# A change to a kernel

A Trainium2 kernel in raw Bass. Each change is traced through the code before it is run; then its result is given, and at the end why.

## The inputs

From the reference program:

~~~python
kernel_name = 'mk_gps_d2_gnn_r8_ed2c9f'
~~~

The reference program's inputs, by name, type and shape:

~~~text
x: float32 [1250, 512]
src: int32 [40000]
dst: int32 [40000]
L0_gnn_gamma: float32 [3, 512]
L0_gnn_beta: float32 [3, 512]
L0_gnn_W: float32 [3, 512, 512]
L0_gnn_b: float32 [3, 512]
L0_mix_Wqkv: float32 [512, 1536]
L0_mix_Wout: float32 [512, 512]
L0_mix_bout: float32 [512]
L0_ffn_gate_w: float32 [16, 512]
L0_ffn_re_w1: float32 [16, 512, 256]
L0_ffn_re_b1: float32 [16, 256]
L0_ffn_re_w2: float32 [16, 256, 512]
L0_ffn_re_b2: float32 [16, 512]
L0_ffn_se_w1: float32 [2, 512, 256]
L0_ffn_se_b1: float32 [2, 256]
L0_ffn_se_w2: float32 [2, 256, 512]
L0_ffn_se_b2: float32 [2, 512]
L1_gnn_W1: float32 [512, 1024]
L1_gnn_a_src1: float32 [4, 256]
L1_gnn_a_dst1: float32 [4, 256]
L1_gnn_b1: float32 [1024]
L1_gnn_W2: float32 [1024, 1024]
L1_gnn_a_src2: float32 [4, 256]
L1_gnn_a_dst2: float32 [4, 256]
L1_gnn_b2: float32 [1024]
L1_gnn_Wfc: float32 [1024, 512]
L1_gnn_bfc: float32 [512]
L1_mix_Wqkv: float32 [1536, 512]
L1_mix_temperature: float32 [8, 1, 1]
L1_mix_Wproj: float32 [512, 512]
L1_mix_bproj: float32 [512]
L1_ffn_gate_w: float32 [512, 16]
L1_ffn_gate_b: float32 [16]
L1_ffn_shared_w1: float32 [512, 768]
L1_ffn_shared_b1: float32 [768]
L1_ffn_shared_w2: float32 [384, 512]
L1_ffn_shared_b2: float32 [512]
L1_ffn_shared_act: float32 [5]
L1_ffn_expert_w1: float32 [16, 512, 768]
L1_ffn_expert_b1: float32 [16, 768]
L1_ffn_expert_w2: float32 [16, 384, 512]
L1_ffn_expert_b2: float32 [16, 512]
L1_ffn_expert_act: float32 [16, 5]
~~~

## The kernel

This version passes the check below. Parts that the changes do not touch are left out, as marked.

~~~python
from contextlib import ExitStack
import concourse.bass as bass
import numpy as np
from concourse import mybir
from concourse.alu_op_type import AluOpType as ALU
ACT = mybir.ActivationFunctionType
AX_X = mybir.AxisListType.X
F32 = mybir.dt.float32
F16 = mybir.dt.float16
BF16 = mybir.dt.bfloat16
I32 = mybir.dt.int32
U16 = mybir.dt.uint16
P = 128
NODES = 1250
TS = 125
NT = NODES // TS
D = 512
KT = D // P
# ... lines 19 to 26 left out
NE = 16
ROW = 532
RING_EXPERTS = 3
def most_pairs(kind):
# ... lines 31 to 33 left out
HEADS = 4
HC = 256
class Arena:
    def __init__(self, whole, start, end):
        self.whole, self.at, self.end = whole, start, end
    def take(self, words, parts=P):
        a = self.at
        self.at += words
        assert self.at <= self.end, (self.at, self.end)
        return self.whole[0:parts, a:a + words]
# ... lines 44 to 48 left out
    def sem(name):
        taken.append(nc.alloc_semaphore(name=f"{name}_{stage}"))
        return taken[-1]
# ... lines 52 to 59 left out
def bcast_mid(ap, n):
    return ap.unsqueeze(1).to_broadcast([ap.shape[0], n, ap.shape[1]])
# ... lines 62 to 65 left out
        sem = stage_semaphores(nc, ctx)
# ... lines 67 to 96 left out
def stage_layernorm(nc, st, ar, kept=None):
# ... lines 98 to 103 left out
        sem = stage_semaphores(nc, ctx)
# ... lines 105 to 145 left out
def stage_mix(nc, st, ar, wqkv, wout, bout, temperature=None):
# ... lines 147 to 165 left out
    with ExitStack() as ctx:
        sem = stage_semaphores(nc, ctx)
# ... lines 168 to 183 left out
        def _(sp):
# ... lines 185 to 193 left out
            else:
                wv = wqkv.rearrange("(k p) n -> p k n", p=P)
                for j in (1, 2, 0):
                    sp.dma_start(w3[:, :, j * D:(j + 1) * D], wv[:, :, j * D:(j + 1) * D]).then_inc(w_loaded, 16)
# ... lines 198 to 200 left out
            sp.dma_start(brow, bout.unsqueeze(0).to_broadcast([TS, D])).then_inc(b_loaded, 16)
        @block.gpsimd
        def _(pool):
            pool.wait_ge(b_loaded, 16)
            pool.tensor_tensor(st.res3, st.res3, bcast_mid(brow, NT), ALU.add).then_inc(res_biased, 1)
        @block.tensor
        def _(pe):
# ... lines 208 to 219 left out
            def kv_pair(t):
# ... lines 221 to 224 left out
                for p in range(PAIRS):
                    at = (p % 2) * (P + 1)
# ... lines 227 to 304 left out
        def _(dve):
            dve.memset(vals[:, :, :, P:P + 1], 1.0).then_inc(ones_set, 1)
            lows = 0
            for n, (what, i) in enumerate(products):
# ... lines 309 to 333 left out
                if what == "q" and i == 0:
# ... lines 335 to 342 left out
                    for p in range(PAIRS):
                        at = (p % 2) * (P + 1)
                        part = kv_bank[p // 2][:, at:at + P + 1]
                        if relu:
                            dve.scalar_tensor_tensor(out=kv[:, p, :], in0=part[:, 0:P], scalar=temp[:, p:p + 1],
                                                     in1=st.blockmask, op0=ALU.mult, op1=ALU.mult).then_inc(kv_masked, 1)
                        else:
                            dve.tensor_tensor(kv[:, p, :], part[:, 0:P], st.blockmask, ALU.mult).then_inc(kv_masked, 1)
                        dve.tensor_scalar(ks[:, p, :], st.blockmask, part[:, P:P + 1], None,
                                          ALU.mult).then_inc(kv_masked, 1)
            for n, (p, c) in enumerate(pc):
# ... lines 354 to 364 left out
                dve.tensor_tensor(ot[:, p, c0:c0 + cn], st.bank[2 * (n % 2)][:, 0:cn], part,
                                  ALU.mult).then_inc(o_ready, 1)
# ... lines 367 to 372 left out
    return eng.value_load(cell, min_val=0, max_val=top)
def stage_adjacency(nc, st, ar, src, dst):
# ... lines 375 to 380 left out
    ends = ar.take(2 * 3).rearrange("p (m j) -> p m j", m=2)
# ... lines 382 to 396 left out
    with ExitStack() as ctx:
        sem = stage_semaphores(nc, ctx)
# ... lines 399 to 429 left out
        def _(dve):
# ... lines 431 to 436 left out
            for m, op in enumerate((ALU.min, ALU.max)):
                dve.tensor_reduce(ends[:, m, 0:FULL], nodes[:, 1, 0:FULL, :], AX_X, op).then_inc(step, 1)
# ... lines 439 to 441 left out
            for m in range(2):
                for j in range(3):
                    r = P if j < FULL else REST
                    dve.tensor_scalar(ends10[0:r, m, j, :], st.ones[0:r, 0:NT], ends[0:r, m, j:j + 1], None,
                                      ALU.mult).then_inc(ends_ready, 1)
# ... lines 447 to 456 left out
            dve.scalar_tensor_tensor(out=least, in0=least, scalar=tile_hi, in1=most,
                                     op0=ALU.is_lt, op1=ALU.mult).then_inc(step, 1)
            dve.wait_ge(step, 10)
            dve.tensor_reduce(hit, least.rearrange("p (g u) -> p g u", u=GROUP), AX_X, ALU.max).then_inc(step, 1)
            dve.wait_ge(step, 11)
            dve.scalar_tensor_tensor(out=cand[:, 0, :], in0=hit, scalar=-BIG, in1=group_no,
                                     op0=ALU.mult, op1=ALU.add).then_inc(step, 1)
            dve.scalar_tensor_tensor(out=cand[:, 1, :], in0=group_no, scalar=1.0, in1=hit,
                                     op0=ALU.add, op1=ALU.mult).then_inc(step, 1)
            dve.wait_ge(step, 13)
            dve.tensor_reduce(bound_f[:, 0:1], cand[:, 0, :], AX_X, ALU.min).then_inc(step, 1)
            dve.tensor_reduce(bound_f[:, 1:2], cand[:, 1, :], AX_X, ALU.max).then_inc(step, 1)
            dve.wait_ge(step, 15)
            dve.tensor_scalar(hit[:, 0:1], bound_f[:, 0:1], 0.0, BIG, ALU.is_lt, ALU.mult).then_inc(step, 1)
# ... lines 471 to 570 left out
def stage_graph(nc, st, ar, gamma, beta, weights, bias):
# ... lines 572 to 586 left out
    X = st.turned
    fc = [(f, c) for f in range(KT) for c in range(3)]
    with ExitStack() as ctx:
        sem = stage_semaphores(nc, ctx)
# ... lines 591 to 601 left out
        def _(sp):
# ... lines 603 to 607 left out
            with sp.Fori(1, LAYERS) as i:
                sp.wait_ge(w_used, i)
                sp.dma_start(w, wv[bass.ds(i, 1)].rearrange("a p k n -> (a p) k n")).then_inc(w_loaded, 16)
        @block.vector
        def _(dve):
# ... lines 613 to 618 left out
            for c in range(3):
# ... lines 620 to 622 left out
                dve.tensor_tensor(diag[:, 0:k * TS].rearrange("p (k n) -> p k n", k=k),
                                  bcast_mid(st.ident[0:TS, 0:TS], k),
                                  bcast_last(dst_norm[:, 4 * c:4 * c + k], TS), ALU.mult).then_inc(diag_ready, 1)
# ... lines 626 to 636 left out
            with dve.Fori(0, LAYERS) as i:
# ... lines 638 to 645 left out
                dve.tensor_tensor(scale, scale, par[:, 0, bass.ds(i * KT, KT)], ALU.mult).then_inc(fold, 1)
                dve.wait_ge(fold, i * 4 + 2)
                dve.tensor_tensor(shift, moments[:, :, 0], scale, ALU.mult).then_inc(fold, 1)
                dve.wait_ge(fold, i * 4 + 3)
                dve.tensor_tensor(shift, par[:, 1, bass.ds(i * KT, KT)], shift, ALU.subtract).then_inc(fold, 1)
                dve.wait_ge(fold, i * 4 + 4)
                for k in range(KT):
                    dve.tensor_scalar(X[:, k, :], X[:, k, :], scale[:, k:k + 1], shift[:, k:k + 1],
                                      ALU.mult, ALU.add).then_inc(x_ready, 1)
                for n, (f, c) in enumerate(fc):
# ... lines 656 to 659 left out
                    dve.tensor_tensor(agg[:, n % 4, 0:cn], st.bank[4 + n % 4][:, 0:cn], dst_row[:, c0:c0 + cn],
                                      ALU.mult).then_inc(agg_scaled, 1)
# ... lines 662 to 710 left out
        def _(act):
# ... lines 712 to 716 left out
            with act.Fori(0, LAYERS) as i:
                act.wait_ge(out_placed, (i + 1) * 12)
                act.nop().then_inc(own_free, 1)
                act.copy(own_bias, par[:, 2, bass.ds(i * KT, KT)]).then_inc(own_set, 1)
# ... lines 721 to 732 left out
    with ExitStack() as ctx:
# ... lines 734 to 736 left out
        def _(dve):
            for s in range(NT):
                part = st.counts[:, s, s * TS:(s + 1) * TS]
                dve.tensor_tensor(part, part, st.ident[0:TS, 0:TS], ALU.add).then_inc(looped, 1)
            dve.wait_ge(looped, NT)
# ... lines 742 to 764 stand in the diff
    rt.act5 = ar.take(total * 5) if kind.swiglu else None
    rt.clamps = ar.take(total * 4) if kind.swiglu else None
# ... lines 767 to 779 stand in the diff
    combine, bias1, act5, clamps = rt.combine, rt.bias1, rt.act5, rt.clamps
    w1, w2 = rt.shared_w1, rt.shared_w2
    comb = combine.rearrange("p (t e) -> p t e", t=NT)
    gw_rows = ar.take(D, NE)
# ... lines 784 to 788 left out
    comb_t = ar.take(NODES, total)
# ... lines 790 to 795 left out
    SLOTS, MAX_PAIRS = kind.slots, rt.most_pairs
# ... lines 797 to 800 left out
    step_no, ended = ar.take(2 * MAX_PAIRS, TS), ar.take(2 * MAX_PAIRS * NE, TS)
    ended = ended.rearrange("p (g e) -> p g e", e=NE)
    expert_f, even = ar.take(2 * MAX_PAIRS, TS), ar.take(MAX_PAIRS, TS)
    pairs_f = ar.take(1, TS)
    lap = ar.take(2 * MAX_PAIRS, TS)
# ... lines 806 to 826 left out
    with ExitStack() as ctx:
        sem = stage_semaphores(nc, ctx)
# ... lines 829 to 835 left out
        w1_loaded, w2_loaded = [sem(f"w1_loaded{n}") for n in range(kind.shared)], sem("w2_loaded")
# ... lines 837 to 840 left out
        down_ready, down_added = sem("down_ready"), sem("down_added")
        block = ctx.enter_context(nc.Block())
        @block.sync
        def _(sp):
            if kind.gate_b:
                sp.dma_start(gw, ins[kind.gate_w].rearrange("(k p) e -> p k e", p=P)).then_inc(gw_loaded, 16)
                sp.dma_start(gb, ins[kind.gate_b].unsqueeze(0).to_broadcast([TS, NE])).then_inc(gb_loaded, 16)
                sp.dma_start(act5[:, 0:NE * 5].rearrange("p (o x) -> p o x", o=1),
                             ins[kind.act].rearrange("e a -> (e a)").unsqueeze(0).unsqueeze(0)
                             .to_broadcast([P, 1, NE * 5])).then_inc(act_loaded, 16)
                sp.dma_start(act5[:, NE * 5:],
                             ins[kind.sact].unsqueeze(0).to_broadcast([P, 5])).then_inc(act_loaded, 16)
            else:
                sp.dma_start(gw_rows, ins[kind.gate_w]).then_inc(gw_loaded, 16)
            sp.dma_start(b1_rows[0:NE * per, :], ins[kind.b1].rearrange("e (f n) -> (e f) n", n=brow_w)).then_inc(b_loaded, 16)
            sb1 = ins[kind.sb1].rearrange("(f n) -> f n", n=brow_w) if SW else ins[kind.sb1].rearrange("e (f n) -> (e f) n", n=brow_w)
            sp.dma_start(b1_rows[NE * per:NB, :], sb1).then_inc(b_loaded, 16)
            s1 = [ins[kind.sw1]] if SW else [ins[kind.sw1][n] for n in range(kind.shared)]
            s2 = [ins[kind.sw2]] if SW else [ins[kind.sw2][n] for n in range(kind.shared)]
            for n in range(kind.shared):
                sp.dma_start(w1[n], s1[n].rearrange("(k p) n -> p k n", p=P)).then_inc(w1_loaded[n], 16)
            for n in range(kind.shared):
                sp.dma_start(w2[n], s2[n].rearrange("(k p) n -> p k n", p=P)).then_inc(w2_loaded, 16)
# ... lines 864 to 869 stand in the diff
            for out, by in ((levels, SLOTS), (step_no, 1), (even, 2)):
                pool.iota(out, pattern=[[by, out.shape[1]]], base=0, channel_multiplier=0,
                          allow_small_or_imprecise_dtypes=True).then_inc(iotas_ready, 1)
            pool.iota(rt.rows[:, :, D], pattern=[[TS, NT]], base=1, channel_multiplier=1,
# ... lines 874 to 877 left out
            for k in range(kind.top):
                for t in range(NT):
                    pool.indirect_dma_start(
                        out=rt.routed, out_offset=bass.IndirectOffsetOnAxis(
                            ap=rt.place[:, k, t:t + 1].bitcast(mybir.dt.uint32), axis=0),
                        in_=rt.rows[:, t, :], in_offset=None).then_inc(rt.scattered, 16)
        @block.tensor
        def _(pe):
# ... lines 886 to 910 left out
            for m, (n, c, f) in enumerate(units):
                c0, cn = CHUNKS[c]
                pe.wait_ge(w1_loaded[n], 16)
# ... lines 914 to 929 left out
            for t in range(NT):
                c, at = t // 4, (t % 4) * TS
                last = pe.transpose(st.bank[1 + c][0:total, at:at + TS], comb[:, t, :], st.ident[0:TS, 0:TS])
            last.then_inc(comb_turned, 1)
            pe.wait_ge(w2_loaded, 16 * (kind.shared + 2))
# ... lines 935 to 937 left out
            for t in range(NT):
                pe.wait_ge(hid_ready, NU - F * (2 - t // 4))
                if t >= len(DOWN):
                    pe.wait_ge(down_added, t - len(DOWN) + 1)
# ... lines 942 to 1000 left out
        def find_places(dve):
            done = [0]
            def link(ins):
                done[0] += 1
                ins.then_inc(chain, 1)
                dve.wait_ge(chain, done[0])
# ... lines 1007 to 1015 left out
            ends, other = steps, ends_a
            for by in (1, 2, 4, 8):
                link(dve.tensor_copy(other[:, 0:by], ends[:, 0:by]))
                link(dve.tensor_tensor(other[:, by:], ends[:, by:], ends[:, 0:NE - by], ALU.add))
                ends, other = other, (ends_b if other is ends_a else ends_a)
            link(dve.tensor_tensor(base, ends, steps, ALU.subtract))
            link(dve.tensor_scalar(base, base, float(SLOTS), None, ALU.mult))
            link(dve.tensor_tensor(place_f, within, run[:, 0:NT, :], ALU.add))
            dve.nop().then_inc(counts_used, 1)
            link(dve.tensor_tensor(place_f, place_f, bcast_mid(base, NT), ALU.add))
            for k in range(kind.top):
                link(dve.scalar_tensor_tensor(out=pick, in0=rank, scalar=float(k), in1=place_f,
                                              op0=ALU.is_equal, op1=ALU.mult))
                link(dve.tensor_reduce(slot_f[:, k, :], pick, AX_X, ALU.add))
            link(dve.tensor_copy(rt.place, slot_f))
            link(dve.tensor_copy(rt.rows[:, :, D + 1:D + 1 + NE], comb[:, :, 0:NE]))
            dve.nop().then_inc(slots_known, 1)
            link(dve.tensor_tensor(ended, bcast_last(step_no, NE), bcast_mid(ends, 2 * MAX_PAIRS), ALU.is_ge))
            link(dve.tensor_reduce(expert_f, ended, AX_X, ALU.add))
            link(dve.tensor_scalar(expert_f, expert_f, float(NE - 1), None, ALU.min))
            link(dve.tensor_copy(rt.expert_of, expert_f))
# ... lines 1037 to 1043 stand in the diff
            link(dve.tensor_reduce(pairs_f, even, AX_X, ALU.add))
            link(dve.tensor_scalar(pairs_f, pairs_f, -1.0, None, ALU.add))
            link(dve.tensor_copy(rt.pairs, pairs_f))
        @block.vector
        def _(dve):
            if SW:
# ... lines 1050 to 1052 left out
                dve.scalar_tensor_tensor(out=exps, in0=raw, scalar=-1.0, in1=raw,
                                         op0=ALU.mult, op1=ALU.min).then_inc(clamp_step, 1)
# ... lines 1055 to 1058 left out
                dve.tensor_scalar(both[:, 0], both[:, 1], -1.0, None, ALU.mult).then_inc(clamp_step, 1)
# ... lines 1060 to 1066 left out
            if kind.gate_b:
                dve.tensor_tensor(logits, lg, bcast_mid(gb, NT), ALU.add).then_inc(soft, 1)
# ... lines 1069 to 1071 left out
            dve.tensor_reduce(top1, logits, AX_X, ALU.max).then_inc(step, 1)
# ... lines 1073 to 1075 left out
            dve.tensor_reduce(total_p, probs, AX_X, ALU.add).then_inc(step, 1)
# ... lines 1077 to 1079 left out
            dve.tensor_tensor(probs, probs, bcast_last(total_p, NE), ALU.mult).then_inc(step, 1)
# ... lines 1081 to 1087 left out
            dve.tensor_tensor(equal, equal, tri, ALU.mult).then_inc(step, 1)
# ... lines 1089 to 1091 left out
            dve.tensor_reduce(rank, above, AX_X, ALU.add).then_inc(step, 1)
            dve.wait_ge(step, 10)
            dve.tensor_scalar(mask, rank, float(kind.top), None, ALU.is_lt).then_inc(mask_ready, 1)
            dve.tensor_scalar(picked, rank, float(kind.top), None, ALU.is_lt).then_inc(soft, 1)
            if SW:
                dve.wait_ge(soft, 2)
                dve.tensor_tensor(picked, picked, probs, ALU.mult).then_inc(soft, 1)
                dve.wait_ge(soft, 3)
            else:
                dve.tensor_reduce(top1, probs, AX_X, ALU.max).then_inc(soft, 1)
# ... lines 1102 to 1104 left out
                dve.tensor_tensor(picked, picked, logits, ALU.mult).then_inc(soft, 1)
                dve.wait_ge(soft, 6)
            dve.tensor_reduce(total_p, picked, AX_X, ALU.add).then_inc(step, 1)
# ... lines 1108 to 1110 left out
            dve.tensor_tensor(comb[:, :, 0:NE], picked, bcast_last(total_p, NE), ALU.mult).then_inc(comb_ready, 1)
            dve.wait_ge(comb_ready, 1)
            find_places(dve)
            if SW:
# ... lines 1115 to 1117 left out
                own = act5[:, NE * 5:]
# ... lines 1119 to 1124 left out
                def mix(m):
# ... lines 1126 to 1129 left out
                    dve.scalar_tensor_tensor(out=S, in0=G, scalar=own[:, 1:2], in1=S,
                                             op0=ALU.mult, op1=ALU.mult).then_inc(mixed, 1)
                    dve.wait_ge(mixed, m + 1)
                    dve.wait_ge(up_clipped, m + 1)
                    dve.scalar_tensor_tensor(out=hid[n][:, f, c0:c0 + cn], in0=U, scalar=own[:, 2:3], in1=S,
                                             op0=ALU.add, op1=ALU.mult).then_inc(hid_ready, 1)
# ... lines 1136 to 1140 left out
            for t in range(NT):
                dve.wait_ge(down_ready, t + 1)
                dve.scalar_tensor_tensor(out=st.res3[:, t, :], in0=st.bank[DOWN[t % len(DOWN)]][0:TS, :],
                                         scalar=kind.shared_weight, in1=st.res3[:, t, :],
                                         op0=ALU.mult, op1=ALU.add).then_inc(down_added, 1)
def stage_attention(nc, st, ar, ins):
    slots_w = ar.take(5 * NT * ONCOL, TS)
    st.slots = slots_w.rearrange("p (s t d) -> p s t d", s=5, t=NT)
    region = ar.take(2 * NT * (NODES // 2))
    rows = ar.take(4 * NODES)
    st.turned = rows.rearrange("p (k n) -> p k n", k=KT)
    spare = ar.take(2 * NODES)
    st.brow = ar.take(HEADS * HC, TS)
    diag = ar.take(8 * TS, TS).rearrange("p (b n) -> p b n", b=2)
    small = [ar.take(NT * HEADS, TS).rearrange("p (t h) -> p t h", t=NT) for _ in range(6)]
    st.top_own, st.top_all, st.top_col, st.top_diag = (
        ar.take(HEADS, TS), ar.take(HEADS, TS), ar.take(1, HEADS), ar.take(HEADS, HEADS))
# ... lines 1158 to 1162 left out
def region_views(region):
    w = region[:, 0:8 * HEADS * HC]
    at = 8 * HEADS * HC
# ... lines 1166 to 1172 left out
def stage_project(nc, st, region, spare, small, weight, a_src, a_dst, bias, layer):
# ... lines 1174 to 1178 left out
    with ExitStack() as ctx:
        sem = stage_semaphores(nc, ctx)
# ... lines 1181 to 1185 left out
        def _(sp):
            sp.dma_start(w, weight.rearrange("(k p) n -> p k n", p=P)).then_inc(w_loaded, 16)
            for i, a in enumerate((a_src, a_dst)):
                sp.dma_start(a_rows[:, i].rearrange("p h c -> p (h c)"),
                             a.rearrange("h c -> (h c)").unsqueeze(0).to_broadcast([TS, HEADS * HC])).then_inc(a_loaded, 16)
            sp.dma_start(st.brow, bias.unsqueeze(0).to_broadcast([TS, HEADS * HC])).then_inc(bias_loaded, 16)
            sp.wait_ge(bias_loaded, 16)
        @block.gpsimd
        def _(pool):
            if layer == 0:
                pool.memset(st.slots[:, :, :, HC:ONCOL], 1.0).then_inc(ones_set, 1)
# ... lines 1197 to 1256 left out
def stage_attend(nc, st, region, rows, spare, diag, small):
# ... lines 1258 to 1267 left out
    with ExitStack() as ctx:
        sem = stage_semaphores(nc, ctx)
# ... lines 1270 to 1278 left out
        def _(dve):
            dve.tensor_reduce(top_own, score_src.rearrange("p t h -> p h t"), AX_X, ALU.max).then_inc(tops_reduced, 1)
            dve.wait_ge(tops_turned, 1)
            dve.tensor_reduce(st.top_col, st.bank[6][0:HEADS, 0:TS], AX_X, ALU.max).then_inc(top_found, 1)
            dve.wait_ge(top_found, 1)
            dve.tensor_scalar(st.top_diag, st.ident[0:HEADS, 0:HEADS], st.top_col, None, ALU.mult).then_inc(top_found, 1)
# ... lines 1285 to 1287 left out
            dve.tensor_tensor(by_target, score_dst, bcast_mid(top_all, NT), ALU.add).then_inc(shift, 1)
            dve.tensor_tensor(minus_one, score_src, bcast_mid(top_all, NT), ALU.subtract).then_inc(shift, 1)
            dve.wait_ge(shift, 2)
            dve.tensor_scalar(by_target, by_target, 0.0, -0.8, ALU.max, ALU.mult).then_inc(shift, 1)
            dve.wait_ge(factors_ready, 3)
            dve.tensor_scalar(minus_one, by_one, -1.0, None, ALU.mult).then_inc(minus_ready, 1)
            def spread(head, c):
# ... lines 1295 to 1298 left out
                dve.tensor_tensor(diag[:, n % 2, 0:k * TS].rearrange("p (k n) -> p k n", k=k),
                                  bcast_mid(st.ident[0:TS, 0:TS], k),
                                  bcast_last(by_target[:, 4 * c:4 * c + k, head], TS),
                                  ALU.mult).then_inc(diag_ready, 1)
            def weigh(u, s):
# ... lines 1304 to 1307 left out
                dve.scalar_tensor_tensor(out=prob[:, u % 2, s, :], in0=excess[:, n % EXCESS, :],
                                         scalar=by_one[:, s, head:head + 1], in1=st.counts16[:, s, d0:d0 + HALF],
                                         op0=ALU.add, op1=ALU.mult).then_inc(prob_ready, 1)
            def output(u, j):
# ... lines 1312 to 1318 left out
                dve.scalar_tensor_tensor(out=st.slots[:, head, t, 0:HC], in0=bank[0:TS, 0:HC],
                                         scalar=inv[:, n % 2:n % 2 + 1],
                                         in1=st.brow[:, head * HC:(head + 1) * HC],
                                         op0=ALU.mult, op1=ALU.add).then_inc(out_placed, 1)
# ... lines 1323 to 1404 left out
def stage_linear(nc, st, region, weight, bias):
    w_flat, a_rows, gt = region_views(region)
    w = w_flat[:, 0:8 * D].rearrange("p (k n) -> p k n", k=8)
    with ExitStack() as ctx:
        sem = stage_semaphores(nc, ctx)
# ... lines 1410 to 1414 left out
        def _(sp):
            sp.dma_start(st.brow[:, 0:D], bias.unsqueeze(0).to_broadcast([TS, D])).then_inc(b_loaded, 16)
            sp.dma_start(w, weight.rearrange("(k p) n -> p k n", p=P)).then_inc(w_loaded, 16)
        @block.gpsimd
        def _(pool):
            pool.wait_ge(b_loaded, 16)
            pool.tensor_tensor(st.res3, st.res3, bcast_mid(st.brow[:, 0:D], NT), ALU.add).then_inc(res_biased, 1)
# ... lines 1422 to 1453 left out
        def _(dve):
            dve.wait_ge(res_biased, 1)
            for t in range(NT):
                dve.wait_ge(y_ready, t + 1)
                dve.tensor_tensor(st.res3[:, t, :], st.res3[:, t, :], st.bank[t % 2][0:TS, :],
                                  ALU.add).then_inc(y_added, 1)
def stage_routed(nc, st, ar, kind, ins, rt, out):
    F, W, SW = kind.blocks, kind.w1_cols, kind.swiglu
    R = RING_EXPERTS
    TILES = 2 * rt.most_pairs
    PARTS = 2 if SW else 1
# ... lines 1465 to 1473 stand in the diff
    y = [ar.take(D) for _ in range(2)]
    spare_row = ar.take(1)
    taken_by = ar.take(1)
    to_row = ar.take(TILES + 2).bitcast(I32)
    weight = ar.take(TILES + 2)
    own_row = [ar.take(1).bitcast(I32) for _ in range(2)]
    if SW:
        own_act = [ar.take(5) for _ in range(2)]
        own_clamp = [ar.take(4).rearrange("p (m a) -> p m a", m=2) for _ in range(2)]
        clamps = rt.clamps.rearrange("p (m x) -> p m x", m=2)
        gate, up, sig = ([ar.take(F * P) for _ in range(2)] for _ in range(3))
    UP = [[0, 1], [2, 3]] if SW else [[0], [2]]
    HT, XT, DOWN = 4, 5, [6, 7]
# ... lines 1487 to 1493 stand in the diff
            sem("hid_turned"), sem("ht_placed"), sem("down_ready"), sem("y_made"))
# ... lines 1495 to 1501 stand in the diff
        def expert_of(eng, g):
            return eng.value_load(rt.expert_of[0:1, bass.ds(g, 1)], min_val=0, max_val=NE - 1)
        def ring_of(eng, g):
            return eng.value_load(rt.ring_of[0:1, bass.ds(g, 1)], min_val=0, max_val=R - 1)
# ... lines 1506 to 1524 stand in the diff
            if out is None:
                sp.dma_start(st.res3, sums[1:NODES + 1, :].rearrange("(t p) d -> p t d", p=TS)).then_inc(sums_read, 16)
            else:
                sp.dma_start(out, sums[1:NODES + 1, :]).then_inc(sums_read, 16)
            sp.wait_ge(sums_read, 16)
        @block.gpsimd
# ... lines 1531 to 1561 stand in the diff
            def turn(g, b, loads):
                pe.wait_ge(rows_loaded[b], loads)
                pe.wait_ge(xt_placed, g + 1)
                for k in range(KT):
                    last = pe.transpose(st.bank[XT][:, k * P:(k + 1) * P], rows[b][:, k * P:(k + 1) * P], st.ident)
                last.then_inc(rows_turned, 1)
            def raise_up(g, b):
                e, r = expert_of(pe, g), ring_of(pe, g)
                pe.wait_ge(w1_loaded, e * 32 + 32)
                pe.wait_ge(up_biased, g + 1)
                pe.wait_ge(xt_placed, g + 2)
# ... lines 1573 to 1579 stand in the diff
                pe.wait_ge(ht_placed, g + 1)
                pe.wait_ge(hid_ready, g + 1)
                for f in range(F):
                    last = pe.transpose(st.bank[HT][:, f * P:(f + 1) * P], hid[b][:, f * P:(f + 1) * P], st.ident)
                last.then_inc(hid_turned, 1)
            def bring_down(g, b):
                e, r = expert_of(pe, g), ring_of(pe, g)
                pe.wait_ge(w2_loaded, e * 16 + 16)
                pe.wait_ge(y_made, g + 1)
# ... lines 1589 to 1595 stand in the diff
            turn(0, 0, 16)
            turn(1, 1, 16)
            raise_up(0, 0)
            more = more_pairs(pe)
            with pe.Fori(0, more) as i:
# ... lines 1601 to 1606 left out
            g = more * 2 + 1
# ... lines 1608 to 1613 left out
        def _(act):
            def load(g, b):
                act.dma_start(rows[b], rt.routed[bass.ds(g * P, P), :]).then_inc(rows_loaded[b], 16)
            def place_hidden(g, b):
                act.wait_ge(hid_turned, g + 1)
                act.copy(ht[b].rearrange("p f n -> p (f n)"), st.bank[HT][:, 0:F * P]).then_inc(ht_placed, 1)
            def squash(g, b):
                if SW:
                    act.wait_ge(clipped, g + 1)
                    act.activation(sig[b], gate[b], ACT.Sigmoid, scale=own_act[b][:, 0:1]).then_inc(sig_ready, 1)
                else:
                    act.wait_ge(up_biased, g + 3)
                    act.activation(hid[b], biased[b], ACT.Gelu).then_inc(hid_ready, 1)
            def weigh(g, b):
                act.wait_ge(row_known, g + 1)
                act.wait_ge(row_copied, g + 1)
                act.wait_ge(down_ready, g + 2)
                act.activation(y[b], st.bank[DOWN[b]], ACT.Copy, scale=weight[:, bass.ds(g, 1)]).then_inc(y_made, 1)
            act.wait_ge(rt.scattered, 16 * kind.top * NT)
            load(0, 0)
            load(1, 1)
            act.nop().then_inc(ht_placed, 1)
            act.nop().then_inc(y_made, 2)
            for b in range(2):
                act.wait_ge(row_known, b + 1)
                load(2 + b, b)
            squash(0, 0)
            more = more_pairs(act)
            with act.Fori(0, more) as i:
                for b in (1, 0):
# ... lines 1644 to 1647 left out
                    act.wait_ge(row_known, g + 2)
# ... lines 1649 to 1655 left out
            for b in range(2):
                act.wait_ge(rows_loaded[b], more * 16 + 32)
                act.nop().then_inc(loads_over, 1)
        @block.vector
        def _(dve):
            def place(g, b):
# ... lines 1662 to 1664 left out
                token = rows[b][:, D:D + 1]
                if not (isinstance(g, int) and g == 0):
                    dve.wait_ge(row_known, g)
                dve.tensor_scalar(taken_by, token, 0.0, spare_row, ALU.is_equal, ALU.mult).then_inc(own_set, 1)
                dve.tensor_copy(weight[:, bass.ds(g, 1)], rows[b][:, bass.ds(e + (D + 1), 1)])
                dve.wait_ge(own_set, g + 1)
                dve.tensor_tensor(to_row[:, bass.ds(g, 1)], taken_by, token, ALU.add).then_inc(row_known, 1)
            def bias(g, b):
                r = ring_of(dve, g)
# ... lines 1674 to 1680 stand in the diff
                e = expert_of(dve, g)
                pairs = biased[b].rearrange("p (n m) -> p m n", m=2)
                lo, hi = own_clamp[b][:, 0], own_clamp[b][:, 1]
                dve.tensor_copy(own_act[b], rt.act5[:, bass.ds(e * 5, 5)]).then_inc(mixed, 1)
                dve.tensor_copy(own_clamp[b], clamps[:, :, bass.ds(e * 2, 2)]).then_inc(mixed, 1)
# ... lines 1686 to 1690 left out
                dve.scalar_tensor_tensor(out=sig[b], in0=gate[b], scalar=own_act[b][:, 1:2], in1=sig[b],
                                         op0=ALU.mult, op1=ALU.mult).then_inc(mixed, 1)
                dve.wait_ge(mixed, g * 4 + 4)
                dve.scalar_tensor_tensor(out=hid[b], in0=up[b], scalar=own_act[b][:, 2:3], in1=sig[b],
                                         op0=ALU.add, op1=ALU.mult).then_inc(hid_ready, 1)
# ... lines 1696 to 1703 left out
            more = more_pairs(dve)
# ... lines 1705 to 1715 left out
DYN = 12790
def build(nc, ins, out):
    with ExitStack() as ctx:
        words = 53200
        whole = ctx.enter_context(nc.sbuf_tensor("arena", [P, words], F32))
        st = State()
        st.bank = [ctx.enter_context(nc.psum_tensor(f"bank{i}", [P, 512], F32)) for i in range(8)]
        st.bank = [b[:, :] for b in st.bank]
        held = Arena(whole, 0, DYN)
        st.res3 = held.take(NT * D, TS).rearrange("p (t d) -> p t d", d=D)
        st.ident = held.take(P)
        st.ones = held.take(P)
        st.blockmask = held.take(P)
        st.tri = held.take(256, TS)
# ... lines 1730 to 1735 stand in the diff
                     for n, kind in enumerate((L0_EXPERTS, L1_EXPERTS))]
        st.sums = nc.dram_tensor("token_sums", (P * (-(-(NODES + 1 + P) // P)), D), F32, kind="Internal").ap()
        st.made_rows = [(made, ROW) for made in st.routed] + [(st.sums, D)]
        st.routed_zeroed = nc.alloc_semaphore(name="routed_zeroed")
        stage_setup(nc, st, ins["x"])
        ar = Arena(whole, DYN, words)
        st.counts_words = ar.take(NT * NODES, TS)
        st.counts = st.counts_words.rearrange("p (t n) -> p t n", t=NT)
        st.turned = ar.take(KT * NODES).rearrange("p (k n) -> p k n", k=KT)
        mid = ar.at
        stage_layernorm(nc, st, Arena(whole, mid, words))
        stage_mix(nc, st, SplitArena(whole, [(mid, words), (DYN, DYN + NT * NODES)]),
                  ins["L0_mix_Wqkv"], ins["L0_mix_Wout"], ins["L0_mix_bout"])
        own = Arena(whole, mid, words)
        st.in_deg, st.out_deg = own.take(NT, TS), own.take(NT, TS)
        stage_adjacency(nc, st, Arena(whole, own.at, words), ins["src"], ins["dst"])
        stage_graph(nc, st, Arena(whole, own.at, words), ins["L0_gnn_gamma"], ins["L0_gnn_beta"],
                    ins["L0_gnn_W"], ins["L0_gnn_b"])
        ar = Arena(whole, DYN, words)
        st.turned = ar.take(KT * NODES).rearrange("p (k n) -> p k n", k=KT)
# ... lines 1756 to 1758 left out
        own = Arena(whole, DYN, words)
        own.take(5 * NT * ONCOL + 2 * NT * (NODES // 2))
        st.turned = own.take(KT * NODES).rearrange("p (k n) -> p k n", k=KT)
# ... lines 1762 to 1766 left out
        ar = Arena(whole, DYN, words)
        st.turned = ar.take(KT * NODES).rearrange("p (k n) -> p k n", k=KT)
# ... lines 1769 to 1771 left out
class SplitArena:
    def __init__(self, whole, ranges):
        self.parts = [Arena(whole, a, b) for a, b in ranges]
    def take(self, words, parts=P):
        for a in self.parts:
            if a.at + words <= a.end:
                return a.take(words, parts)
        raise AssertionError("no room")
# ... lines 1780 to 1792 left out
~~~

## The check

Each version is built for the chip and then run in the instruction-level simulator with its race detector on. The run must end, and the outputs must be finite and agree with the reference within bounds. A version can fail by a data race, a semaphore race, a deadlock, NaN or inf, wrong values, a read of memory that it has not written, or a refusal by the build. The simulator fills memory that was never written with NaN and refuses most reads of bytes that still belong to an earlier tile. The race detector takes semaphore waits and drains, with what follows from them, as order. Queue order serves between TensorE's matmuls and transposes, except in the row-tile case below; on another engine it does not order a compute instruction's write after an earlier compute instruction's read, whatever the distance. It also counts as data races, when nothing orders them, two engines on one PSUM bank and 32-partition quadrant, reads included; two matmuls from different row tiles of one tiling mode into one bank and quadrant; and two Pool instructions in which different Q7 cores both read or both write the same 16 partitions, the cores being counted from each operand's start partition. A wait on an engine's compute instruction covers its earlier compute instructions. Most reads of SBUF or PSUM bytes last written under another tensor's name are refused, padding included.

## Change 1, to the kernel above

~~~diff
--- before.py
+++ after.py
@@ -742,23 +742,40 @@
             dve.tensor_copy(st.counts16, st.counts)
 class L0_EXPERTS:
     top, shared, shared_weight, swiglu = 4, 2, 0.5, False
-    slots = P
+    slots, early = P, 3
     ff, blocks, w1_cols = 256, 2, 256
     gate_w, gate_b = "L0_ffn_gate_w", None
     w1, b1, w2, b2 = "L0_ffn_re_w1", "L0_ffn_re_b1", "L0_ffn_re_w2", "L0_ffn_re_b2"
     sw1, sb1, sw2, sb2 = "L0_ffn_se_w1", "L0_ffn_se_b1", "L0_ffn_se_w2", "L0_ffn_se_b2"
 class L1_EXPERTS:
     top, shared, shared_weight, swiglu = 2, 1, 1.0, True
-    slots = P
+    slots, early = P, 1
     ff, blocks, w1_cols = 384, 3, 768
     gate_w, gate_b = "L1_ffn_gate_w", "L1_ffn_gate_b"
     w1, b1, w2, b2 = "L1_ffn_expert_w1", "L1_ffn_expert_b1", "L1_ffn_expert_w2", "L1_ffn_expert_b2"
     sw1, sb1, sw2, sb2 = "L1_ffn_shared_w1", "L1_ffn_shared_b1", "L1_ffn_shared_w2", "L1_ffn_shared_b2"
     act, sact = "L1_ffn_expert_act", "L1_ffn_shared_act"
+def load_expert(sp, rt, kind, ins, e):
+    if e:
+        sp.wait_ge(rt.w1_loaded, 32 * e)
+    w1, w2, b1 = rt.slot_parts(rt.ring[:, RING_EXPERTS - 1 - e % RING_EXPERTS, :])
+    sp.dma_start(w1, ins[kind.w1][e].rearrange("(k p) n -> p k n", p=P)).then_inc(rt.w1_loaded, 16)
+    sp.dma_start(b1, ins[kind.b1][e].unsqueeze(0).to_broadcast([P, kind.w1_cols])).then_inc(rt.w1_loaded, 16)
+    if e:
+        sp.wait_ge(rt.w2_loaded, 16 * e)
+    sp.dma_start(w2, ins[kind.w2][e].rearrange("(f p) n -> p f n", p=P)).then_inc(rt.w2_loaded, 16)
 def stage_experts(nc, st, ar, kind, ins, kept, out=None):
     total = NE + kind.shared
     rt = State()
     rt.most_pairs = most_pairs(kind)
+    W, F = kind.w1_cols, kind.blocks
+    SLOT = KT * W + F * D + W
+    rt.ring = ar.whole[:, ar.end - RING_EXPERTS * SLOT:ar.end].rearrange("p (r n) -> p r n", r=RING_EXPERTS)
+    rt.slot_parts = lambda slot: (slot[:, 0:KT * W].rearrange("p (k n) -> p k n", k=KT),
+                                  slot[:, KT * W:KT * W + F * D].rearrange("p (f n) -> p f n", f=F),
+                                  slot[:, KT * W + F * D:SLOT])
+    rt.w1_loaded, rt.w2_loaded, rt.sums_set = (
+        nc.alloc_semaphore(name=f"{what}_{kind.top}") for what in ("w1_loaded", "w2_loaded", "sums_set"))
     rt.routed, rt.sums = st.routed[0 if out is None else 1], st.sums
     rt.combine = ar.take(NT * total, TS)
     rt.bias1 = ar.take(total * kind.w1_cols // P)
@@ -767,13 +784,15 @@
     rt.place = ar.take(kind.top * NT, TS).bitcast(I32).rearrange("p (k t) -> p k t", k=kind.top)
     rt.expert_of, rt.ring_of = (ar.take(2 * rt.most_pairs, TS).bitcast(I32) for _ in range(2))
     rt.done_by = ar.take(NE, TS).bitcast(I32)
+    rt.landed_by = [ar.take(2 * rt.most_pairs, TS).bitcast(I32) for _ in range(2)]
     rt.pairs = ar.take(1, TS).bitcast(I32)
     rt.scattered = nc.alloc_semaphore(name=f"scattered_{kind.top}")
     rt.rows = kept
-    rt.shared_w1 = [ar.take(KT * kind.w1_cols).rearrange("p (k n) -> p k n", k=KT) for _ in range(kind.shared)]
-    rt.shared_w2 = [ar.take(kind.blocks * D).rearrange("p (f n) -> p f n", f=kind.blocks) for _ in range(kind.shared)]
-    stage_front(nc, st, Arena(ar.whole, ar.at, ar.end), kind, ins, rt)
-    stage_routed(nc, st, SplitArena(ar.whole, [(DYN, DYN + KT * NODES + NT * ROW), (ar.at, ar.end)]),
+    own = ar if out is None else Arena(ar.whole, *st.counts16_at)
+    rt.shared_w1 = [own.take(KT * kind.w1_cols).rearrange("p (k n) -> p k n", k=KT) for _ in range(kind.shared)]
+    rt.shared_w2 = [own.take(kind.blocks * D).rearrange("p (f n) -> p f n", f=kind.blocks) for _ in range(kind.shared)]
+    stage_front(nc, st, Arena(ar.whole, ar.at, ar.end - kind.early * SLOT), kind, ins, rt)
+    stage_routed(nc, st, SplitArena(ar.whole, [(DYN, DYN + KT * NODES + NT * ROW), (ar.at, ar.end - RING_EXPERTS * SLOT)]),
                  kind, ins, rt, out)
 def stage_front(nc, st, ar, kind, ins, rt):
     total, F, SW = NE + kind.shared, kind.blocks, kind.swiglu
@@ -864,6 +883,11 @@
             sp.dma_start(b2[0:NE, :], ins[kind.b2]).then_inc(w2_loaded, 16)
             sb2 = ins[kind.sb2].unsqueeze(0) if SW else ins[kind.sb2]
             sp.dma_start(b2[NE:total, :], sb2).then_inc(w2_loaded, 16)
+            for e in range(kind.early):
+                load_expert(sp, rt, kind, ins, e)
+            for t in range(NT):
+                sp.wait_ge(down_added, t + 1)
+                sp.dma_start(rt.sums[1 + t * TS:1 + (t + 1) * TS, :], st.res3[:, t, :]).then_inc(rt.sums_set, 16)
         @block.gpsimd
         def _(pool):
             pool.memset(comb[:, :, NE:total], kind.shared_weight).then_inc(shared_set, 1)
@@ -1037,7 +1061,15 @@
             for r in range(RING_EXPERTS, NE, RING_EXPERTS):
                 link(dve.tensor_scalar(lap, expert_f, RING_EXPERTS - 0.5, -float(RING_EXPERTS), ALU.is_gt, ALU.mult))
                 link(dve.tensor_tensor(expert_f, expert_f, lap, ALU.add))
+            link(dve.tensor_scalar(expert_f, expert_f, -1.0, RING_EXPERTS - 1.0, ALU.mult, ALU.add))
             link(dve.tensor_copy(rt.ring_of, expert_f))
+            link(dve.tensor_tensor(ended, ended, bcast_mid(ends, 2 * MAX_PAIRS), ALU.mult))
+            link(dve.tensor_reduce(lap, ended, AX_X, ALU.max))
+            for odd in range(2):
+                link(dve.tensor_scalar(expert_f, lap, 0.5, 0.25 - 0.5 * odd, ALU.mult, ALU.add))
+                link(dve.tensor_scalar(expert_f, expert_f, 8388608.0, -8388608.0, ALU.add, ALU.add))
+                link(dve.tensor_scalar(expert_f, expert_f, 1.0, 16.0, ALU.max, ALU.mult))
+                link(dve.tensor_copy(rt.landed_by[odd], expert_f))
             link(dve.tensor_scalar(base, ends, 1.0, None, ALU.add))
             link(dve.tensor_copy(rt.done_by, base))
             link(dve.tensor_scalar(even, even, ends[:, NE - 1:NE], None, ALU.is_lt))
@@ -1465,9 +1497,7 @@
     WP = W // PARTS
     rows = [ar.take(ROW) for _ in range(2)]
     xt = [ar.take(KT * P).rearrange("p (k n) -> p k n", k=KT) for _ in range(2)]
-    w1r = ar.take(R * KT * W).rearrange("p (r k n) -> p r k n", r=R, k=KT)
-    w2r = ar.take(R * F * D).rearrange("p (r f n) -> p r f n", r=R, f=F)
-    b1r = ar.take(R * W).rearrange("p (r n) -> p r n", r=R)
+    W2_AT, B1_AT = KT * W, KT * W + F * D
     biased = [ar.take(W) for _ in range(2)]
     hid = [ar.take(F * P) for _ in range(2)]
     ht = [ar.take(F * P).rearrange("p (f n) -> p f n", f=F) for _ in range(2)]
@@ -1487,7 +1517,7 @@
     with ExitStack() as ctx:
         sem = stage_semaphores(nc, ctx)
         rows_loaded = [sem("rows_loaded_even"), sem("rows_loaded_odd")]
-        w1_loaded, w2_loaded, sums_set, sums_read = sem("w1_loaded"), sem("w2_loaded"), sem("sums_set"), sem("sums_read")
+        w1_loaded, w2_loaded, sums_read = rt.w1_loaded, rt.w2_loaded, sem("sums_read")
         rows_turned, xt_placed, row_known = sem("rows_turned"), sem("xt_placed"), sem("row_known")
         spare_set, up_ready, up_biased, hid_ready = sem("spare_set"), sem("up_ready"), sem("up_biased"), sem("hid_ready")
         hid_turned, ht_placed, down_ready, y_made = (
@@ -1495,7 +1525,7 @@
         own_set, clipped, sig_ready, mixed = sem("own_set"), sem("clipped"), sem("sig_ready"), sem("mixed")
         row_copied, all_added = sem("row_copied"), sem("all_added")
         loads_over, add_begun = sem("loads_over"), sem("add_begun")
-        landed = nc.alloc_semaphore(name=f"landed_{kind.top}")
+        landed = [nc.alloc_semaphore(name=f"landed{b}_{kind.top}") for b in range(2)]
         block = ctx.enter_context(nc.Block())
         def more_pairs(eng):
             return eng.value_load(rt.pairs[0:1, 0:1], min_val=1, max_val=rt.most_pairs - 1)
@@ -1506,19 +1536,10 @@
         sums = rt.sums
         @block.sync
         def _(sp):
-            for e in range(NE):
-                r = e % R
-                if e:
-                    sp.wait_ge(w1_loaded, 32 * e)
+            for e in range(kind.early, NE):
                 if e >= R:
                     sp.wait_ge(down_ready, sp.value_load(rt.done_by[0:1, e - R:e - R + 1], min_val=1, max_val=TILES + 1))
-                sp.dma_start(w1r[:, r], ins[kind.w1][e].rearrange("(k p) n -> p k n", p=P)).then_inc(w1_loaded, 16)
-                sp.dma_start(b1r[:, r], ins[kind.b1][e].unsqueeze(0).to_broadcast([P, W])).then_inc(w1_loaded, 16)
-                if e:
-                    sp.wait_ge(w2_loaded, 16 * e)
-                sp.dma_start(w2r[:, r], ins[kind.w2][e].rearrange("(f p) n -> p f n", p=P)).then_inc(w2_loaded, 16)
-                if e == 0:
-                    sp.dma_start(sums[1:NODES + 1, :].rearrange("(t p) d -> p t d", p=TS), st.res3).then_inc(sums_set, 16)
+                load_expert(sp, rt, kind, ins, e)
             sp.wait_ge(w1_loaded, 32 * NE)
             sp.wait_ge(w2_loaded, 16 * NE)
             sp.wait_ge(all_added, 1)
@@ -1531,31 +1552,40 @@
         def _(pool):
             pool.iota(spare_row, pattern=[[0, 1]], base=NODES + 1, channel_multiplier=1,
                       allow_small_or_imprecise_dtypes=True).then_inc(spare_set, 1)
-            pool.wait_ge(sums_set, 16)
+            pool.wait_ge(rt.sums_set, 16 * NT)
+            def know_row(g, b, column):
+                pool.wait_ge(row_known, g + 1)
+                pool.tensor_copy(own_row[b], column).then_inc(row_copied, 1)
             def add_rows(g, b):
-                pool.wait_ge(row_known, g + 1)
-                pool.wait_ge(landed, g * 16)
-                pool.tensor_copy(own_row[b], to_row[:, bass.ds(g, 1)]).then_inc(row_copied, 1)
                 pool.wait_ge(y_made, g + 3)
                 pool.wait_ge(row_copied, g + 2)
                 pool.nop().then_inc(add_begun, 1)
                 pool.indirect_dma_start(
                     out=sums, out_offset=bass.IndirectOffsetOnAxis(ap=own_row[b].bitcast(mybir.dt.uint32), axis=0),
-                    in_=y[b], in_offset=None, compute_op=ALU.add).then_inc(landed, 16)
+                    in_=y[b], in_offset=None, compute_op=ALU.add).then_inc(landed[b], 16)
+            def earlier_landed(g):
+                for odd in range(2):
+                    pool.wait_ge(landed[odd], pool.value_load(rt.landed_by[odd][0:1, bass.ds(g, 1)],
+                                                              min_val=16, max_val=16 * TILES))
+            def tile(i, g, b):
+                pool.wait_ge(landed[b], i * 16 + (16 - 16 * b))
+                know_row(g, b, to_row[:, bass.ds(g, 1)])
+                earlier_landed(g)
+                add_rows(g, b)
             pool.nop().then_inc(row_copied, 1)
-            pool.wait_ge(row_known, 1)
-            pool.tensor_copy(own_row[0], to_row[:, 0:1]).then_inc(row_copied, 1)
-            pool.wait_ge(y_made, 3)
-            pool.wait_ge(row_copied, 2)
-            pool.indirect_dma_start(
-                out=sums, out_offset=bass.IndirectOffsetOnAxis(ap=own_row[0].bitcast(mybir.dt.uint32), axis=0),
-                in_=y[0], in_offset=None, compute_op=ALU.add).then_inc(landed, 16)
+            know_row(0, 0, to_row[:, 0:1])
+            add_rows(0, 0)
+            know_row(1, 1, to_row[:, 1:2])
+            pool.wait_ge(landed[0], 16)
+            add_rows(1, 1)
+            tile(0, 2, 0)
             more = more_pairs(pool)
-            with pool.Fori(0, more) as i:
+            with pool.Fori(1, more) as i:
                 for b in (1, 0):
-                    add_rows(i * 2 + (2 - b), b)
-            add_rows(more * 2 + 1, 1)
-            pool.wait_ge(landed, more * 32 + 32)
+                    tile(i, i * 2 + (2 - b), b)
+            tile(more, more * 2 + 1, 1)
+            for b in range(2):
+                pool.wait_ge(landed[b], more * 16 + 16)
             pool.nop().then_inc(all_added, 1)
         @block.tensor
         def _(pe):
@@ -1573,7 +1603,7 @@
                 for h in range(PARTS):
                     for k in range(KT):
                         last = pe.matmul(st.bank[UP[b][h]][:, 0:WP], xt[b][:, k, :],
-                                         w1r[:, bass.ds(r, 1), k, h * WP:(h + 1) * WP].rearrange("p a n -> p (a n)"),
+                                         rt.ring[:, bass.ds(r, 1), k * W + h * WP:k * W + (h + 1) * WP].rearrange("p a n -> p (a n)"),
                                          start=(k == 0), stop=(k == KT - 1))
                     last.then_inc(up_ready, 1)
             def turn_hidden(g, b):
@@ -1589,7 +1619,7 @@
                 pe.wait_ge(ht_placed, g + 2)
                 for f in range(F):
                     last = pe.matmul(st.bank[DOWN[b]], ht[b][:, f, :],
-                                     w2r[:, bass.ds(r, 1), f, :].rearrange("p a n -> p (a n)"),
+                                     rt.ring[:, bass.ds(r, 1), W2_AT + f * D:W2_AT + (f + 1) * D].rearrange("p a n -> p (a n)"),
                                      start=(f == 0), stop=(f == F - 1))
                 last.then_inc(down_ready, 1)
             pe.nop().then_inc(down_ready, 1)
@@ -1674,7 +1704,7 @@
                 for h in range(PARTS):
                     dve.wait_ge(up_ready, g * PARTS + (h + 1))
                     own = dve.tensor_tensor(biased[b][:, h * WP:(h + 1) * WP], st.bank[UP[b][h]][:, 0:WP],
-                                            b1r[:, bass.ds(r, 1), h * WP:(h + 1) * WP].rearrange("p a n -> p (a n)"),
+                                            rt.ring[:, bass.ds(r, 1), B1_AT + h * WP:B1_AT + (h + 1) * WP].rearrange("p a n -> p (a n)"),
                                             ALU.add)
                 own.then_inc(up_biased, 1)
             def swiglu(g, b):
@@ -1730,6 +1760,7 @@
         st.eps, st.eps6 = held.take(1), held.take(1)
         st.inv = held.take(2, TS)
         st.iota16 = held.take(NODES // 2, EC).bitcast(F16)
+        st.counts16_at = (held.at, held.at + NT * NODES // 2)
         st.counts16 = held.take(NT * NODES // 2, TS).bitcast(U16).rearrange("p (t n) -> p t n", t=NT)
         st.before = held.take(TS, TS)
         st.routed = [nc.dram_tensor(f"routed_rows{n}", (P * (most_pairs(kind) * 2 + 2), ROW), F32, kind="Internal").ap()
~~~

### Trace

**Step 1. Hunks.**
- Kinds: `early` is 3 for L0 and 1 for L1. New `load_expert` writes `rt.ring` slots and increments `rt.w1_loaded`, `rt.w2_loaded`.
- `stage_experts`: `SLOT`, a ring at the arena's top, three stage-outliving semaphores, `rt.landed_by`, L1 shared weights in `counts16`'s words, and a smaller front arena.
- Front sync: early expert loads, then ten stores of `res3` into `sums`.
- `find_places`: mirrored `ring_of`, and `landed_by` from `ended`, `lap`, `expert_f`.
- Routed: `w1r/w2r/b1r` become slices of `rt.ring`; `landed` becomes two semaphores; sync starts at `kind.early`.
- Pool: `add_rows` split into `know_row`, `earlier_landed`, `tile`; the loop starts at 1.
- PE and DVE operands move to `rt.ring`. `counts16_at` is recorded.

**Step 2. Ring geometry.** L0: `SLOT` = 4·256 + 2·512 + 256 = 2304 words. L1: 3072 + 1536 + 768 = 5376. Expert 0 goes to slot 2, expert 1 to slot 1, expert 2 to slot 0, expert 3 to slot 2. The front arena gives up the top `early` slots: 6912 words in L0 (all three), 5376 in L1 (slot 2, where expert 0 lands). Early loads stay out of front buffers. `stage_routed` ends its second range at `ar.end - 3*SLOT`. The PE's w1 slice starts at k·W + h·WP, w2 at `W2_AT` + f·D, and bias at `B1_AT`, matching `slot_parts`. The full front sum cannot be formed, since its takes are partly left out.

**Step 3. Ring index.** After the modulus, `expert_f` is 0, 1 or 2. Mult by -1 and add 2 gives 2, 1, 0, which agrees with `load_expert`.

**Step 4. L1 shared weights.** They need 3072 + 1536 = 4608 words; `counts16_at` spans 10·1250/2 = 6250. `counts16` serves the attend stages, before the L1 experts. The words fit, and the loads write them before the PE reads, under `w1_loaded[n]` and `w2_loaded`.

**Step 5. Expert loads.** For e = 1, `wait_ge(rt.w1_loaded, 32)` precedes the issue, so one expert is in flight per count. In the routed stage e = 3 waits for `done_by[0]` before slot 2 is rewritten. L1 starts at e = 1 with slots 1 and 0 first used there. The 32e and 16e totals continue across the stages. This holds.

**Step 6. Sums.** Store t waits for `down_added` ≥ t+1 and reads `res3[:, t]`, written by that op. Ten increments make 160, and Pool waits for `16 * NT` = 160. Every increment is required, so shared counting does no harm.

**Step 7. landed_by.** `ended * ends` with max gives the number of tiles before the current expert, n. Even-parity tiles among them are ceil(n/2), odd floor(n/2). For n = 5: 2.5 + 0.25 = 2.75 rounds to 3; 2.5 - 0.25 = 2.25 rounds to 2. For n = 0, odd: -0.25 ends at most 0 and `max 1` lifts it. Values are times 16, at least 16. The tiles named were all issued before tile g ≥ 2, so no wait is unsatisfiable. Two tiles of one expert hold different tokens, and only its last tile has spare rows. A final padding tile has n = total and waits for all. Rows therefore do not collide in `sums`. The front's scatters into `rt.routed` already run unordered on disjoint rows.

**Step 8. Landed counts.** Odd tile g = 2i+1 waits `landed[1]` ≥ 16i; odd tiles before it number i. Even g = 2i+2 waits `landed[0]` ≥ 16i+16; even tiles before it number i+1. Tiles: 0, 1, 2, then loop i = 1 gives 3, 4; the last trip i = more-1 gives 2·more-1, 2·more; finally 2·more+1. Final waits of 16·more+16 per parity are right. One DMA per semaphore is in flight, so no semaphore race appears.

**Step 9. own_row.** Copy g overwrites `own_row[b]`, last read by DMA g-2. The wait on `landed[b]` comes before `know_row`, so the copy is ordered. It is the index buffer only.

**Step 10. What frees y[b]?** The writer is ScalarE in `weigh(g, b)`: `act.wait_ge(row_known, g + 1)`, `act.wait_ge(row_copied, g + 1)`, `act.wait_ge(down_ready, g + 2)`, then `act.activation(y[b], ...)`. The reader is the accumulate DMA of tile g-2. `row_copied` starts with one nop, and the copy of tile k brings it to k+2. So `row_copied` ≥ g+1 means the copy for tile g-1 is done.

Before the change that copy stood behind `pool.wait_ge(landed, g * 16)`, which for tile g-1 means tiles 0..g-2 have landed. That covered y[b].

After the change, take g = 2, b = 0. ScalarE waits `row_copied` ≥ 3, given by `know_row(1, 1, ...)`. Pool's order is `add_rows(0, 0)` (issues the DMA reading `y[0]`), `know_row(1, 1, ...)`, and only then `pool.wait_ge(landed[0], 16)`. The copy needs only `row_known` ≥ 2. Hence `row_copied` reaches 3 while the tile-0 DMA may still be reading `y[0]`.

Middle trip, g = 9, b = 1: `row_copied` ≥ 10 is the copy for tile 8, which waited `landed[0]` for tile 6, not `landed[1]` for tile 7. Tile 7 reads `y[1]`, the buffer being written.

**Step 11. Could another wait cover it?** `row_known` comes from DVE and `down_ready` from the PE; neither printed chain depends on the landing. `add_begun` precedes a DMA. At best before `weigh(2)` it shows tile 1 begun, whose Pool waits include `landed[0]` ≥ 16, so an unseen ScalarE wait could cover g = 2. For g = 9, tile 8 begun gives tile 6 landed plus earlier experts' tiles; with tile 7 of the same expert as tile 8, tile 7's landing is not included. Tile 9 begun cannot be awaited, since it needs `y_made` from this very write. 5000 pairs over 16 experts in tiles of 128 give several tiles per expert, so such neighbours occur. Pool program order covers only the issue; the Trainium skill's page on DMA bandwidth and descriptors gives the full completion increment as the proof that data has moved.

**Step 12. add_begun.** Tile 0 now increments it too, so its count is one ahead. No printed line waits for it; no verdict rests on it.

**Step 13. Weighing.** Ring, index arithmetic, semaphore totals and accumulation rows hold. The y double buffer has lost its guard: ScalarE's write to `y[b]` for tile g is unordered with the DMA read of tile g-2. The detector judges by order, not by luck of timing, so a data race is expected in the first routed stage, ahead of any value comparison.

Verdict before the run: it fails with a data race (chance of passing: 7 in 100).

### Result

The version failed with a data race.

~~~text
RaceCondition: Single-core race (core 0)
WRITE(arena) without proper synchronization with prior op READ(arena) that updates landed0_4 to 16, but this WRITE only waited on landed0_4 >= 0. The prior op is SDMA packets on SWDGE queue 0 (qPoolDynamic) engines 0,1,2,3,4,5,6,7,8,9,10,11,12,13,14,15 (#40 on engine 0).
Prior Instruction I-4757 :  PL DMACopy out=[dt.float32@token_sums_set:[[512, 1408], [1, 512]]] in=[dt.float32@arena_set+16414:[[53200, 128], [1, 512]], dt.uint32@arena_set+17552:[[53200, 128], [1, 1]], R[Pool_last_index_4755]] queue=qPoolDynamic mode=Copy oob_is_err=True cce_op=AluOpType.add single_packet=False ant_dge_precooked=False  update:S[landed0_4]+=16
Current Instruction I-5555 : ACT Activation out=[dt.float32@arena_set+16414:[[53200, 128], [1, 512]]] in=[dt.float32@bank6_set:[[512, 128], [1, 512]], 0, dt.float32@arena_set:R[Activation_tmp_5553][[53200, 128], [1, 1]], 0] func=ActivationFunctionType.Copy  update:S[y_made_4541]++1
~~~

## Trying a fix

Step 10 found this fault: tile 0's DMA reads `y[0]` (arena+16414) and raises `landed0_4` to 16, while ScalarE rewrites it on `landed0_4 >= 0`. Requiring tile g's own copy, already behind `landed[b]`, supplies the order. Step 12's extra `add_begun` count is also removed.

~~~diff
--- before.py
+++ after.py
@@ -1560,5 +1560,6 @@
                 pool.wait_ge(y_made, g + 3)
                 pool.wait_ge(row_copied, g + 2)
-                pool.nop().then_inc(add_begun, 1)
+                if not (isinstance(g, int) and g == 0):
+                    pool.nop().then_inc(add_begun, 1)
                 pool.indirect_dma_start(
                     out=sums, out_offset=bass.IndirectOffsetOnAxis(ap=own_row[b].bitcast(mybir.dt.uint32), axis=0),
@@ -1657,5 +1658,5 @@
             def weigh(g, b):
                 act.wait_ge(row_known, g + 1)
-                act.wait_ge(row_copied, g + 1)
+                act.wait_ge(row_copied, g + 2)
                 act.wait_ge(down_ready, g + 2)
                 act.activation(y[b], st.bank[DOWN[b]], ACT.Copy, scale=weight[:, bass.ds(g, 1)]).then_inc(y_made, 1)
~~~

With `row_copied` at g+2, the copy of tile g is done, and Pool made it only after tile g-2 landed. That copy needs `row_known` g+1 and tile g-1's `y_made`, both earlier in ScalarE's order, so no cycle appears. Two accumulates may still be in flight. The remaining risk is how the detector sees their scattered rows in `sums`. Chance of passing: 80 in 100.

The patched version passed the check.

By the printed lines, waiting for tile g's own copy orders the write to `y[b]`, and the pass agrees, so the fault is cured; the patched version was not run on a chip. Two accumulates can still be in flight. The price is that `weigh` for tile g now also waits until Pool has issued tile g-1's DMA. The `add_begun` guard guesses at a left-out waiter, and no run tested it alone.

## Why change 1 failed

Before the change, the copy for tile g-1 stood behind that tile's own `pool.wait_ge(landed, g * 16)`, a count of 16(g-1), so ScalarE's wait on `row_copied` also proved that tile g-2 had landed.

The deciding rule, from the Trainium skill's page on DMA bandwidth and descriptors, is that the full completion increment proves a DMA finished. Nothing else printed holds the write back, so a chip could send overwritten rows into the sums (not run).

The trace in hindsight. The forecast was right. Step 10 decided it and named the very pair in the message. Its middle trip also recounts correctly: nop plus copies 0 to 8 give 10, and tile 8 waits for `landed[0]` at 64, tiles 0, 2, 4 and 6.

Step 11 left open an unseen ScalarE wait for g = 2; the result settles that none covers it. Step 12's `add_begun` count has no printed waiter. The patched version restores the former count, so its pass does not tell whether the extra count did harm. Step 2 could not form the front's full space total; the patched version built and ran.

To carry over. When one completion semaphore is split per buffer, or a copy moves ahead of a landing wait, recompute for each waiter on that copy's semaphore which DMA it still proves finished, and compare that with the buffer the waiter overwrites.
